# A change to a kernel

A Trainium2 kernel in raw Bass. Each change is traced through the code before it is run; then its result is given, and at the end why.

## The inputs

The reference program's inputs, by name, type and shape:

~~~text
x: float32 [6250, 128]
src: int32 [206250]
dst: int32 [206250]
edge_attr_96: float32 [206250, 96]
L0_gnn_W1l: float32 [128, 128]
L0_gnn_b1l: float32 [128]
L0_gnn_W1r: float32 [128, 128]
L0_gnn_b1r: float32 [128]
L0_gnn_a1: float32 [4, 32]
L0_gnn_c1: float32 [128]
L0_gnn_g1: float32 [128]
L0_gnn_be1: float32 [128]
L0_gnn_W2l: float32 [128, 128]
L0_gnn_b2l: float32 [128]
L0_gnn_W2r: float32 [128, 128]
L0_gnn_b2r: float32 [128]
L0_gnn_a2: float32 [4, 32]
L0_gnn_c2: float32 [128]
L0_gnn_g2: float32 [128]
L0_gnn_be2: float32 [128]
L0_gnn_W3l: float32 [128, 128]
L0_gnn_b3l: float32 [128]
L0_gnn_W3r: float32 [128, 128]
L0_gnn_b3r: float32 [128]
L0_gnn_a3: float32 [1, 128]
L0_gnn_c3: float32 [128]
L0_gnn_g3: float32 [128]
L0_gnn_be3: float32 [128]
L1_gnn_u: float32 [64, 64]
L1_gnn_W1: float32 [288, 256]
L1_gnn_b1: float32 [256]
L1_gnn_gamma: float32 [256]
L1_gnn_beta: float32 [256]
L1_gnn_W2: float32 [256, 128]
L1_gnn_b2: float32 [128]
~~~

## The kernel

This version passes the check below. Parts that the changes do not touch are left out, as marked.

~~~python
import concourse.bass as bass
from concourse import mybir
from contextlib import ExitStack
F32 = mybir.dt.float32
I32 = mybir.dt.int32
BF16 = mybir.dt.bfloat16
ALU = mybir.AluOpType
ACT = mybir.ActivationFunctionType
AX = mybir.AxisListType
P = 128
N_NODES = 6250
N_EDGES = 206250
F = 128
HEADS = 4
# ... lines 15 to 21 left out
BIG = 1e30
TILES = 26
CHUNK = TILES * P
N_CHUNKS = -(-N_EDGES // CHUNK)
E_PAD = N_CHUNKS * CHUNK
LAST_EDGE = N_EDGES - 1 - (N_CHUNKS - 1) * CHUNK
# ... lines 28 to 42 stand in the diff
N_PAD = ROUNDS * NROWS
EMPTY_BASE = N_PAD - P
LAST_P = (N_NODES - (ROUNDS - 1) * NROWS) // NB
assert LAST_P * NB == N_NODES - (ROUNDS - 1) * NROWS
MAX_ITEMS = N_CHUNKS + N_NODES // P
MAX_ITEMS += MAX_ITEMS % 2
MIN_PAIRS, MAX_PAIRS = N_CHUNKS // 2, MAX_ITEMS // 2
assert N_CHUNKS % 2 == 0
XW = F + HEADS
PARTS = 3
M_ALPHA, M_ONE, M_MAX = F, F + HEADS, F + HEADS + 1
MSG = M_MAX + HEADS
# ... lines 55 to 66 stand in the diff
        def sb(name, shape, dt=F32):
            return ctx.enter_context(nc.sbuf_tensor(name, shape, dt))
        def sem(name):
            return ctx.enter_context(nc.semaphore(name))
        def sems(name, n):
            return [sem(f"{name}{i}") for i in range(n)]
        def scratch(name, shape, dt=F32):
            return nc.dram_tensor(name, shape, dt, kind="Internal").ap()
        xl_tab = scratch("xl_tab", (N_PAD, XW))
# ... lines 76 to 79 left out
        ident = sb("ident", [P, P])
        ones = sb("ones", [1, P])
        ones_h = sb("ones_h", [PARTS, P], BF16)
        neg_big = sb("neg_big", [P, 1])
# ... lines 84 to 103 left out
        nwin = sb("nwin", [1, N_CHUNKS])
        zero_row = sb("zero_row", [1, N_CHUNKS])
        tab_row = sb("tab_row", [1, 2, N_CHUNKS])
        lo_f = sb("lo_f", [1, N_CHUNKS])
        pairs_i = sb("pairs_i", [1, 3], I32)
        k_col = sb("k_col", [P, 1])
        past = sb("past", [P, N_CHUNKS + 1])
        own = sb("own", [P, N_CHUNKS])
# ... lines 112 to 122 stand in the diff
        ea = sb("ea", [P, 2, TILES, D_EDGE])
        st_old = sb("st_old", [P, 2, ROW])
        st_new = sb("st_new", [P, 2, ROW])
# ... lines 126 to 130 left out
        neg_dst = sb("neg_dst", [P, 2, TILES])
        dist = sb("dist", [P, 2, 4, P])
        S = sb("S", [P, 2, TILES, P])
        ST = sb("ST", [P, TILES, P])
# ... lines 135 to 156 stand in the diff
        none_pen = sb("none_pen", [P, 1])
        chunk_max = sb("chunk_max", [P, HEADS])
        dmax = sb("dmax", [P, 2, HEADS])
# ... lines 160 to 204 left out
        all_dst = xl_flat[0:2 * N_CHUNKS, XL_FREE:XL_FREE + CHUNK // 2].bitcast(I32)
        all_digit = msg_flat[0:2 * N_CHUNKS, 0:CHUNK // 2].bitcast(I32)
        all_digits = [s_flat[0:2 * N_CHUNKS, S_FREE + w * (CHUNK // 4):S_FREE + (w + 1) * (CHUNK // 4)].bitcast(BF16) for w in range(2)]
        bn = sb("bn", [P, 8, 2])
        bn_sum = sb("bn_sum", [P, 2, 4])
# ... lines 210 to 220 stand in the diff
        eT_ps = flat[0:D_EDGE, 1024:1024 + NROWS]
        lr_ps = PS[:, 3:3 + NB, 0:2 * XW]
        out_ps = [flat[:, q * 1024:q * 1024 + NROWS] for q in range(2)]
# ... lines 224 to 238 left out
        idx_loaded = sems("idx_loaded", 2)
        item_loaded = sems("item_loaded", 2)
# ... lines 241 to 248 stand in the diff
        spread = sem("spread")
        spread_read = sem("spread_read")
        onehotT_done = sem("onehotT_done")
        onehot_done = sems("onehot_done", NG)
        expanded = sems("expanded", NG)
        z_done = sems("z_done", NG)
        logit_done = sems("logit_done", NG)
        logitT_done = sem("logitT_done")
        runs_done = sem("runs_done")
        open_done = sem("open_done")
# ... lines 259 to 265 stand in the diff
        shifted_done = sem("shifted_done")
        alpha_done = sem("alpha_done")
        msg_done = sems("msg_done", NG)
# ... lines 269 to 275 left out
        x_loaded = sems("x_loaded", 2)
        st_loaded = sems("st_loaded", 2)
        n_stored = sems("n_stored", 2)
# ... lines 279 to 291 left out
        fx_loaded = sems("fx_loaded", 2)
# ... lines 293 to 315 left out
        out_stored = sems("out_stored", 2)
# ... lines 317 to 322 left out
        def rounds_of(ap, r):
            return ap[bass.ds(r * NROWS, NROWS), :].rearrange("(p j) f -> p j f", j=NB)
        def over_blocks(ap):
            return ap.unsqueeze(1).to_broadcast([P, NB, ap.shape[1]])
# ... lines 327 to 333 stand in the diff
            def did(self, instruction):
                instruction.then_inc(self.sem, 1)
# ... lines 336 to 340 left out
        def rounds(eng, lags, step):
# ... lines 342 to 345 left out
            pairs = (ROUNDS - lag) // 2
# ... lines 347 to 364 left out
        def _(sp):
            for q in range(2):
                sp.sem_inc(n_stored[q], stored_value)
                sp.sem_inc(out_stored[q], 16)
            with nc.allow_non_contiguous_dma(reason="a few numbers"):
                sp.dma_start(lohi[:, 0, :], dst.rearrange("(a c) t e -> a c (t e)", a=1)[:, :, 0]).then_inc(lohi_in, 16)
                sp.dma_start(lohi[:, 1, 0:N_CHUNKS - 1], dst[0:N_CHUNKS - 1].rearrange("(a c) t e -> a c (t e)", a=1)[:, :, CHUNK - 1]).then_inc(lohi_in, 16)
            sp.dma_start(lohi[:, 1, N_CHUNKS - 1:N_CHUNKS], dst[N_CHUNKS - 1].rearrange("(a t) e -> a (t e)", a=1)[:, LAST_EDGE:LAST_EDGE + 1]).then_inc(lohi_in, 16)
            sp.dma_start(all_dst, dst.rearrange("c t e -> c (t e)").rearrange("c (h e) -> (c h) e", h=2)).then_inc(dst_in, 16)
            for l in range(LAYERS):
# ... lines 375 to 377 left out
                sp.dma_start(att_b[:, l, :], att[l].rearrange("h f -> (h f)").partition_broadcast(P)).then_inc(weights_in, 16)
# ... lines 379 to 404 left out
            pairs = sp.value_load(pairs_i[0:1, 1:2], min_val=MIN_PAIRS, max_val=MAX_PAIRS)
# ... lines 406 to 415 left out
            def node_step(stage, windows):
                width = ROW if stage == 0 else ROW_L
                def step(ahead, behind, made):
                    if ahead:
# ... lines 420 to 425 left out
                        if not behind and ahead[1] == 1:
                            sp.sem_inc(spacer, 1)
                            windows.extend(load_item(q, q, with_window=False) for q in range(2))
                    if made:
                        r, q, use = made
                        sp.wait_ge(n_made, r + (1 + stage * ROUNDS))
                        sp.dma_start(rounds_of(xl_tab, r), n_lr[q][:, :, 0, :]).then_inc(n_stored[q], 16)
                        sp.dma_start(rounds_of(xr_tab, r), n_lr[q][:, :, 1, :]).then_inc(n_stored[q], 16)
                        sp.wait_ge(n_first, r + (1 + stage * ROUNDS))
                        sp.dma_start(rounds_of(state, r)[:, :, 0:width], n_new[:, q, :, 0:width]).then_inc(n_stored[q], 16)
                return step
# ... lines 437 to 452 stand in the diff
                if with_window:
                    load_window(base, q)
                return base
            def load_window(base, q):
                sp.dma_start(xr_w[:, q, :], xr_tab[bass.ds(base, P), :]).then_inc(item_loaded[q], 16)
            def load_attributes(k, q):
                ch = sp.value_load(tab[0:1, bass.ds(2 * k, 1)], min_val=0, max_val=N_CHUNKS - 1)
                sp.dma_start(ea[:, q, :, :].rearrange("p t f -> p (t f)"),
                             edge_attr[bass.ds(ch, 1), :, :].rearrange("a p n -> (a p) n")).then_inc(ea_loaded[q], 16)
# ... lines 462 to 464 left out
            for stage in range(LAYERS):
                first = stage == 0
# ... lines 467 to 477 left out
                with sp.Fori(0, last_pair) as i:
                    for q in range(2):
                        k = 2 * i + q
                        here, ahead = window(k, width), window(k + 1, width)
                        sp.wait_ge(onehot_done[NG - 1], (before + k + 1) * 2)
                        sp.sem_inc(spacer, 1)
                        sp.wait_ge(logit_done[NG - 1], (before + k + 1) * 3)
                        sp.sem_inc(spacer, 1)
# ... lines 486 to 522 left out
        def _(pool):
            pool.memset(ident[:, :], 0.0).then_inc(ident_zero, 1)
# ... lines 525 to 527 left out
            pool.affine_select(out=ident[:, :], in_=ident[:, :], compare_op=ALU.not_equal, fill=1.0, base=0,
                               pattern=[[-1, P]], channel_multiplier=1).then_inc(ident_made, 1)
            pool.wait_ge(table_made, 1)
            pairs = pool.value_load(pairs_i[0:1, 1:2], min_val=MIN_PAIRS, max_val=MAX_PAIRS)
            for stage in range(LAYERS):
                for q in range(2):
                    pool.wait_ge(n_stored[q], stored_value * ((stage + 1) * (ROUNDS // 2) + 1))
                pool.sem_inc(spacer, 1)
# ... lines 536 to 552 stand in the diff
                pe.sem_inc(msg_done[g], 2)
            pe.wait_ge(ones_made, 1)
            pe.wait_ge(setup, SETUP_ROW_STEPS)
            pe.matmul(flat[:, 0:2 * N_CHUNKS], ones[0:1, :], tab_row[:, :, :].rearrange("a w c -> a (w c)"),
                      start=True, stop=True).then_inc(tab_bc, 1)
            pe.wait_ge(table_made, 1)
            pairs = pe.value_load(pairs_i[0:1, 1:2], min_val=MIN_PAIRS, max_val=MAX_PAIRS)
# ... lines 560 to 562 left out
            def transform(stage):
                def step(at):
# ... lines 565 to 570 left out
                    for j in range(NB):
                        last = pe.transpose(hT_ps[:, j * P:(j + 1) * P], n_in[q][:, j, :], ident[:, :])
                    last.then_inc(n_T, 1)
                    pe.wait_ge(n_Tc, v)
                    for j in range(NB):
                        pe.matmul(lr_ps[:, j, :], ones_h[:, :], b_parts[:, stage, :, :].rearrange("a s f -> a (s f)"), start=True, stop=False)
                        last = pe.matmul(lr_ps[:, j, :], n_hT[:, j * P:(j + 1) * P], w_lr[:, stage, :, :].rearrange("p s f -> p (s f)"),
                                         start=False, stop=True)
                    last.then_inc(n_prod, 1)
                return step
            for stage in range(LAYERS):
                rounds(pe, (0,), transform(stage))
                def pe_step(opens, closes, begins):
                    def spread_group(item, g):
# ... lines 585 to 587 left out
                        else:
                            pe.wait_ge(spread_read, v * NG - NG + g)
                        a, n = GROUPS[g][0] * P, len(GROUPS[g]) * P
                        pe.matmul(spread_ps[:, 0:n], digit_w[:, :], digits[:, q, a:a + n], start=True, stop=True).then_inc(spread, 1)
                    def expand(g):
                        q, v, use = opens
                        if g == 0:
                            pe.wait_ge(item_loaded[q], use * (16 * ITEM_DMAS))
                        pe.wait_ge(onehotT_done, v * NG - NG + g + 1)
                        if g >= 2:
                            pe.wait_ge(z_done[g - 2], v)
                        for n, t in enumerate(GROUPS[g]):
                            last = pe.matmul(zp[(q + g) % 2][:, n, :], ST[:, t, :], xr_w[:, q, :], start=True, stop=True)
                        last.then_inc(expanded[g], 1)
                    def close(part):
                        q, v, use = closes
# ... lines 604 to 625 stand in the diff
                        q, v, use = closes
                        pe.wait_ge(onehot_done[g], v * 2)
                        pe.wait_ge(msg_done[g], v + 2)
                        for t in GROUPS[g]:
                            last = pe.matmul(agg_ps, S[:, q, t, :], msg[:, t, :], start=t == 0, stop=t == TILES - 1)
                        if g == NG - 1:
                            last.then_inc(agg_done, 1)
                    if closes:
                        close("rows")
                    for g in range(NG):
# ... lines 636 to 639 left out
                        elif opens and g == 1:
                            spread_group(opens, 3)
                        elif opens:
# ... lines 643 to 652 stand in the diff
                            attribute_sums(range(*EA_CUTS[g:g + 2]))
                        if closes:
                            for m in SUMS_AT.get(g - 1, ()):
# ... lines 656 to 659 left out
                pipeline(pe, stage, pairs, last_pair, pe_step)
            pe.wait_ge(consts_in, 16 * CONST_DMAS)
            for h in range(2):
                last = pe.matmul(PS[:, 4, h:h + 1], w1_u[:, h * P:(h + 1) * P], u_col[:, :], start=True, stop=True)
            last.then_inc(hid_bias, 1)
            pe.wait_ge(hid_b, 1)
            def hidden_products(at):
# ... lines 667 to 671 left out
                for j in range(NB):
                    last = pe.transpose(eT_ps[:, j * P:(j + 1) * P], n_e[:, j, :], ident[:, :])
                last.then_inc(e_T, 1)
                pe.wait_ge(e_Tc, v)
                for h in range(2):
                    for m in range(2):
                        cut = slice(m * (NROWS // 2), (m + 1) * (NROWS // 2))
                        pe.matmul(PS[:, 4 + 2 * h + m, 0:NROWS // 2], w1_x[:, h * P:(h + 1) * P], n_hT[:, cut], start=True, stop=False)
                        last = pe.matmul(PS[:, 4 + 2 * h + m, 0:NROWS // 2], w1_e[:, h * P:(h + 1) * P], n_eT[:, cut], start=False, stop=True)
                last.then_inc(hid_ps, 1)
            rounds(pe, (0,), hidden_products)
            def out_products(at, behind):
# ... lines 684 to 689 left out
                for j in range(NB):
                    pe.matmul(out_ps[q][:, j * F:(j + 1) * F], ones_h[:, :], b2_parts[:, :], start=True, stop=False)
                    for h in range(2):
                        last = pe.matmul(out_ps[q][:, j * F:(j + 1) * F], hid_relu[q][:, h, j * P:(j + 1) * P], w2_s[:, h, :],
                                         start=False, stop=h == 1)
                last.then_inc(out_mm, 1)
            rounds(pe, (0, 2), out_products)
        @block.scalar
        def _(act):
            act.wait_ge(table_made, 1)
            pairs = act.value_load(pairs_i[0:1, 1:2], min_val=MIN_PAIRS, max_val=MAX_PAIRS)
            last_pair = act.value_load(pairs_i[0:1, 2:3], min_val=MIN_PAIRS - 1, max_val=MAX_PAIRS - 1)
            def squares_of(y, c):
                for j in range(NB):
                    last = act.activation(n_junk[:, j, :], y[:, j, :], ACT.Square, bias=c[:, 1, j:j + 1], accum_out=c[:, 2, j:j + 1])
# ... lines 705 to 729 left out
            for stage in range(LAYERS):
# ... lines 731 to 733 left out
                def act_step(opens, closes, begins):
                    def onehot(g):
                        q, v, use = opens
                        n = len(GROUPS[g])
                        if g == 0:
                            act.wait_ge(item_loaded[q], use * (16 * ITEM_DMAS))
                            act.wait_ge(negdst_done, v)
                        for m, t in enumerate(GROUPS[g]):
                            last = act.activation(dist[:, (q + g) % 2, m, :], node_row[:, q, :], ACT.Abs, bias=neg_dst[:, q, t:t + 1])
                        last.then_inc(onehot_done[g], 1)
                        act.wait_ge(onehot_done[g], v * 2 - 1)
                        act.activation(S[:, q, GROUPS[g][0]:GROUPS[g][0] + n, :], dist[:, (q + g) % 2, 0:n, :], ACT.Relu, bias=1.0, scale=-1.0)\
# ... lines 746 to 758 stand in the diff
                        n = len(GROUPS[g]) * P
                        act.wait_ge(spread, done)
                        if g >= 2:
                            act.wait_ge(onehotT_done, done - 2)
                        act.activation(distT[:, (q + g) % 2, 0:n], spread_ps[:, 0:n], ACT.Abs, bias=neg_node[:, q:q + 1]).then_inc(spread_read, 1)
                        act.wait_ge(spread_read, done)
                        act.activation(ST[:, GROUPS[g][0]:GROUPS[g][-1] + 1, :].rearrange("p t n -> p (t n)"), distT[:, (q + g) % 2, 0:n], ACT.Relu,
                                       bias=1.0, scale=-1.0).then_inc(onehotT_done, 1)
# ... lines 767 to 771 left out
                    if closes:
                        act.wait_ge(shifted_done, closes[1])
# ... lines 774 to 784 left out
                    if closes:
                        act.wait_ge(dmax_done, closes[1])
# ... lines 787 to 790 left out
            def last_step(ahead, behind, before):
# ... lines 792 to 800 left out
                if before:
                    r = before[0]
                    act.wait_ge(hid_ps, r + 1)
                    for h in range(2):
                        for m in range(2):
                            last = act.activation(hid[h][:, bass.ds(r * NROWS + m * (NROWS // 2), NROWS // 2)],
                                                  PS[:, 4 + 2 * h + m, 0:NROWS // 2], ACT.Identity, bias=bn[:, 0, h:h + 1])
                    last.then_inc(hid_done, 1)
# ... lines 809 to 823 left out
            for m, (to, part) in enumerate(parts):
                if m:
                    act.wait_ge(half_done, m)
                act.activation(to, part(1), ACT.Identity, accum_out=bn_sum[:, 1, m:m + 1]).then_inc(half_done, 1)
            act.wait_ge(mu_done, 1)
            for h in range(2):
                for m in range(3):
                    if h or m:
                        act.wait_ge(sq_done, 3 * h + m)
                    to, part = parts[m]
# ... lines 834 to 838 left out
            def out_step(ahead, behind):
                if ahead:
# ... lines 841 to 843 left out
                    for h in range(2):
                        last = act.activation(hid_relu[q][:, h, :], hid[h][:, bass.ds(r * NROWS, NROWS)], ACT.Relu,
                                              bias=bn[:, 6, h:h + 1], scale=bn[:, 5, h:h + 1])
                    last.then_inc(act_done, 1)
# ... lines 848 to 855 left out
        def _(dve):
            ch = Chain(dve, setup)
            dve.memset(ones[:, :], 1.0).then_inc(ones_made, 1)
# ... lines 859 to 878 left out
            ch.link(dve.reduce_sum(item_f[:, 1:2], own[:, :], axis=AX.X))
            ch.link(dve.scalar_tensor_tensor(item_f[:, 1:2], k_col[:, 0:1], float(P), item_f[:, 1:2], ALU.mult, ALU.add))
            ch.link(dve.tensor_scalar(item_f[:, 2:3], past[:, N_CHUNKS:N_CHUNKS + 1], -1.0, 1.0, ALU.mult, ALU.add))
            ch.link(dve.tensor_tensor(out=item_i[:, 0:1], in0=item_f[:, 0:1], in1=item_f[:, 2:3], op=ALU.mult))
            ch.link(dve.tensor_scalar(item_f[:, 3:4], item_f[:, 1:2], -float(EMPTY_BASE), item_f[:, 2:3], ALU.add, ALU.mult))
            ch.link(dve.tensor_scalar(item_i[:, 1:2], item_f[:, 3:4], float(EMPTY_BASE), None, ALU.add))
            dve.memset(row_pen[:, :], 0.0)
            dve.memset(neg_big[:, :], -BIG)
# ... lines 887 to 892 stand in the diff
            last_pair = dve.value_load(pairs_i[0:1, 2:3], min_val=MIN_PAIRS - 1, max_val=MAX_PAIRS - 1)
            dve.wait_ge(dst_in, 16)
# ... lines 895 to 913 left out
            for whole, parts in ((b_lr.rearrange("a l s f -> a (l s f)"), b_parts[:, :, :, :].rearrange("a l s f -> a (l s f)")),
                                 (b2_r[:, :], b2_parts[:, :])):
                rest, left, part = whole, b_rest[:, 0:whole.shape[1]], b_cut[:, 0:whole.shape[1]]
# ... lines 917 to 931 left out
            def variance_of(c, sq_sem, v, var_sem):
                dve.wait_ge(sq_sem, v)
                dve.tensor_scalar(c[:, 3, :], c[:, 2, :], 1.0 / F, EPS, ALU.mult, ALU.add).then_inc(var_sem, 1)
            def normalized(n, to, y, c, std_sem, v):
                dve.wait_ge(std_sem, v)
                n.link(dve.reciprocal(c[:, 5, :], c[:, 4, :]))
                for j in range(NB):
                    last = dve.tensor_scalar(to(j), y[:, j, :], c[:, 1, j:j + 1], c[:, 5, j:j + 1], ALU.add, ALU.mult)
# ... lines 940 to 957 left out
            def loop_logits(stage, at):
# ... lines 959 to 972 left out
                dve.tensor_tensor(out=n_new[:, q, :, 0:HEADS], in0=n_m[:, :, :], in1=lr[:, :, 1, F:XW], op=ALU.add).then_inc(n_made, 1)
# ... lines 974 to 982 left out
                return step
            def edge_step(stage, opens, closes, begins):
# ... lines 985 to 990 stand in the diff
                    q, v, use = opens
# ... lines 992 to 1002 stand in the diff
                    q, v, use = opens
                    n = len(GROUPS[g])
                    dve.wait_ge(z_done[g], v)
                    dve.scalar_tensor_tensor(am[:, (q + g) % 2, 0:n, :], z[:, (q + g) % 2, 0:n, 0:F], 0.0,
                                             att_relu[:, stage, :].unsqueeze(1).to_broadcast([P, n, F]), ALU.max, ALU.mult)\
# ... lines 1008 to 1018 left out
                def add_linear(g):
                    q, v, use = opens
                    a, n = GROUPS[g][0], len(GROUPS[g])
                    dve.wait_ge(logit_done[g], v * 3 - 1)
                    if stage < LAYERS - 1:
                        part = relu_logit[:, a * HEADS:(a + n) * HEADS].rearrange("p (t h) -> p t h", h=HEADS)
                    else:
                        part = relu_logit[:, a:a + n].unsqueeze(2).to_broadcast([P, n, HEADS])
                    dve.tensor_tensor(out=by_tile(logit[:, q, :])[:, a:a + n, :], in0=part, in1=z[:, (q + g) % 2, 0:n, F:XW],
# ... lines 1028 to 1041 stand in the diff
                def runs():
                    q, v, use = closes
                    dve.wait_ge(logitT_done, v)
                    dve.wait_ge(flag_done[4], v)
                    dve.tensor_tensor_scan(run_up[:, :], row_pen[:, 0:P], lt_ps, -BIG, ALU.add, ALU.max)
                    dve.tensor_tensor_scan(run_down[:, ::-1], row_pen[:, 1:P + 1][:, ::-1], lt_ps[:, ::-1], -BIG, ALU.add, ALU.max)\
# ... lines 1048 to 1068 stand in the diff
                    dve.wait_ge(segmaxT_done, v)
                    dve.tensor_tensor(out=shifted[:, :].rearrange("p (t h) -> p t h", h=HEADS), in0=by_tile(logit[:, q, :]),
                                      in1=by_tile(mb_ps), op=ALU.subtract).then_inc(shifted_done, 1)
                    dve.tensor_tensor(out=msg[:, :, M_MAX:MSG], in0=by_tile(mb_ps),
                                      in1=seg_last[:, :].unsqueeze(2).to_broadcast([P, TILES, HEADS]), op=ALU.mult)
                def message(g):
                    q, v, use = closes
# ... lines 1076 to 1078 left out
                    dve.tensor_tensor(out=msg[:, a:a + n, 0:F].rearrange("p t (h f) -> p t h f", h=HEADS),
                                      in0=xl_g[:, q, a:a + n, 0:F].rearrange("p t (h f) -> p t h f", h=HEADS),
                                      in1=msg[:, a:a + n, M_ALPHA:M_ONE].unsqueeze(3).to_broadcast([P, n, HEADS, F // HEADS]),
                                      op=ALU.mult).then_inc(msg_done[g], 1)
                def new_max():
# ... lines 1084 to 1087 left out
                    dve.tensor_scalar(none_pen[:, :], some[:, :], -1.0, BIG, ALU.add, ALU.mult).then_inc(merge_step, 1)
                    dve.wait_ge(merge_step, v * 4 - 2)
                    dve.tensor_scalar(chunk_max[:, :], agg_ps[:, M_MAX:MSG], none_pen[:, 0:1], None, ALU.add).then_inc(merge_step, 1)
# ... lines 1091 to 1096 left out
                def new_state():
                    q, v, use = closes
                    dve.wait_ge(rescale_done, v)
                    for w, (row, f) in enumerate(((st_old[:, q, C_ACC:C_CNT], rescale[:, 0, :]), (agg_ps[:, 0:F + HEADS], rescale[:, 1, :]))):
# ... lines 1101 to 1103 left out
                        last = dve.tensor_tensor(out=scaled[:, w, F:F + HEADS], in0=row[:, F:F + HEADS], in1=f, op=ALU.mult)
                    last.then_inc(scaled_done, 1)
# ... lines 1106 to 1109 left out
                    dve.tensor_tensor(out=st_new[:, q, C_ACC:C_CNT], in0=scaled[:, 0, :], in1=scaled[:, 1, :], op=ALU.add).then_inc(item_done, 1)
# ... lines 1111 to 1151 left out
            dve.tensor_tensor(out=bn[:, 0, :], in0=PS[:, 4, 0:2], in1=cols1[:, 0, :], op=ALU.add).then_inc(hid_b, 1)
# ... lines 1153 to 1192 left out
            dve.tensor_scalar(bn[:, 3, :], bn[:, 2, :], 1.0 / N_NODES, EPS, ALU.mult, ALU.add).then_inc(bn_var, 1)
# ... lines 1194 to 1197 left out
            dve.tensor_tensor(out=bn[:, 6, :], in0=bn[:, 2, :], in1=cols1[:, 2, :], op=ALU.add).then_inc(bn_done, 1)
# ... lines 1199 to 1217 left out
def kernel(**inputs):
# ... lines 1219 to 1223 left out
    def given(name, a):
        arrays[name] = np.ascontiguousarray(a)
        return nc.dram_tensor(name, a.shape, mybir.dt.from_np(a.dtype), kind="ExternalInput").ap()
    def padded(a, rows, value):
        a = np.asarray(a)
        return np.concatenate([a, np.full((rows - a.shape[0],) + a.shape[1:], value, a.dtype)])
    def by_partition(flat):
        return flat.reshape((N_CHUNKS, TILES, P) + flat.shape[1:]).swapaxes(1, 2)
# ... lines 1232 to 1240 stand in the diff
    }
    for key, name in _LAYER.items():
        args[key] = [given(f"{key}{l}", np.asarray(inputs["L0_gnn_" + name.format(l + 1)])) for l in range(LAYERS)]
    for key in _LAST:
        args[key] = given("last_" + key, np.asarray(inputs["L1_gnn_" + key]))
    args["out"] = nc.dram_tensor("out", (N_NODES, F), F32, kind="ExternalOutput").ap()
    gnn_program(nc, **args)
    r = run_bass_kernel_spmd(nc, [arrays], core_ids=[0])
    return r.results[0]["out"]
~~~

## The check

Each version is built for the chip and then run in the instruction-level simulator with its race detector on. The run must end, and the outputs must be finite and agree with the reference within bounds. A version can fail by a data race, a semaphore race, a deadlock, NaN or inf, wrong values, a read of memory that it has not written, or a refusal by the build. The simulator fills memory that was never written with NaN and refuses most reads of bytes that still belong to an earlier tile. The race detector takes semaphore waits and drains, with what follows from them, as order. Queue order serves between TensorE's matmuls and transposes, except in the row-tile case below; on another engine it does not order a compute instruction's write after an earlier compute instruction's read, whatever the distance. It also counts as data races, when nothing orders them, two engines on one PSUM bank and 32-partition quadrant, reads included; two matmuls from different row tiles of one tiling mode into one bank and quadrant; and two Pool instructions in which different Q7 cores both read or both write the same 16 partitions, the cores being counted from each operand's start partition. A wait on an engine's compute instruction covers its earlier compute instructions. Most reads of SBUF or PSUM bytes last written under another tensor's name are refused, padding included.

## Change 1, to the kernel above

~~~diff
--- before.py
+++ after.py
@@ -28,15 +28,11 @@
 NO_NODE = 100000
 GROUPS = [range(a, min(a + 4, TILES)) for a in range(0, TILES, 4)]
 NG = len(GROUPS)
-PACE = 5
-PAUSES = range(PACE, TILES, PACE)
-STEPS = sorted({PACE * b - 1 for b in range(1, len(PAUSES) + 1)} | {g[-1] + 1 for g in GROUPS})
-SETS = [range(a, b) for a, b in zip([0] + STEPS[:-1], STEPS)]
-SET_OF = [m for m, tiles in enumerate(SETS) for t in tiles]
-PAUSE_FOR = {t: [m for m, tiles in enumerate(SETS) if max(t - PACE - 1, 0) <= tiles[-1] < t - 1] for t in PAUSES}
 SUMS_AT = {2: (0,), 3: (1, 2), 4: (3, 4), 5: (5, 6)}
 EA_CUTS = (0, 4, 9, 16, TILES)
 LH = TILES * HEADS
+SQ = 32
+LP = SQ * HEADS
 NB = 5
 NROWS = NB * P
 ROUNDS = -(-(N_NODES + P) // NROWS)
@@ -55,12 +51,12 @@
 C_ACC, C_DEN, C_CNT, C_EA = HEADS, HEADS + F, 2 * HEADS + F, 2 * HEADS + F + 1
 ROW_L = C_CNT
 ROW = C_EA + D_EDGE
-ITEM_DMAS = 6 + HEADS
+ITEM_DMAS = 4
 XL_FREE = NB * 5 * XW
 S_FREE = TILES * P
 DIGIT = 128
 SETUP_ROW_STEPS = 8
-def gnn_program(nc, x, src_t, dst_t, next_t, dst, edge_attr, node_id, Wl, bl, Wr, br, att, c, g, be,
+def gnn_program(nc, x, edges_t, dst_rows, dst, edge_attr, node_id, Wl, bl, Wr, br, att, c, g, be,
                 u, W1, b1, gamma, beta, W2, b2, out):
     ctx = ExitStack()
     with ctx:
@@ -112,11 +108,9 @@
         item_f = sb("item_f", [P, 4])
         item_i = sb("item_i", [P, 2], I32)
         tab = sb("tab", [1, MAX_ITEMS * 2], I32)
-        idx = sb("idx", [P, 2, TILES], I32)
-        dst_e = sb("dst_e", [P, 2, TILES], I32)
-        dst_next = sb("dst_next", [P, 2, TILES], I32)
-        dst_r = sb("dst_r", [LH, 2, P], I32)
-        tile_ends = sb("tile_ends", [1, 2, TILES, 2], I32)
+        edges = sb("edges", [P, 2, 3, TILES], I32)
+        idx, dst_e, dst_next = edges[:, :, 0, :], edges[:, :, 1, :], edges[:, :, 2, :]
+        dst_r = sb("dst_r", [LP, 2, P], I32)
         node_row = sb("node_row", [P, 2, P])
         xr_w = sb("xr_w", [P, 2, XW])
         xl_g = sb("xl_g", [P, 2, TILES, XW])
@@ -135,22 +129,25 @@
         z = sb("z", [P, 2, 4, XW])
         am = sb("am", [P, 2, 4, F])
         relu_logit = sb("relu_logit", [P, LH])
-        logit = sb("logit", [P, 2, LH])
+        logit = sb("logit", [P, 2, LP])
         seg_last = sb("seg_last", [P, TILES])
-        row_eq = sb("row_eq", [LH, P])
-        row_pen = sb("row_pen", [LH, P + 1])
-        tile_eq = sb("tile_eq", [1, TILES + 1])
-        tile_one = sb("tile_one", [1, TILES])
-        through = sb("through", [1, 2, TILES])
-        through_pen = sb("through_pen", [1, 2, LH])
-        enter_pen = sb("enter_pen", [1, 2, LH])
-        run_up = sb("run_up", [LH, P])
-        run_down = sb("run_down", [LH, P])
-        open_max = sb("open_max", [1, 2, LH + 2])
-        carry = sb("carry", [1, 2, LH])
-        carry_col = sb("carry_col", [LH, 2])
-        up = sb("up", [LH, P])
-        seg_max = sb("seg_max", [LH, P])
+        row_eq = sb("row_eq", [LP, P])
+        row_pen = sb("row_pen", [LP, P + 1])
+        ends = sb("ends", [P, 2, SQ])
+        ends_T = sb("ends_T", [P, 2, SQ])
+        tile_eq = sb("tile_eq", [P, TILES + 1])
+        tile_one = sb("tile_one", [P, TILES])
+        through = sb("through", [P, 2, TILES])
+        through_pen = sb("through_pen", [P, 2, TILES])
+        enter_pen = sb("enter_pen", [P, 2, TILES])
+        run_up = sb("run_up", [LP, P])
+        run_down = sb("run_down", [LP, P])
+        run_T = sb("run_T", [P, 2, SQ])
+        open_max = sb("open_max", [P, 2, TILES + 2])
+        carry = sb("carry", [P, 2, SQ])
+        carry_T = sb("carry_T", [P, 2, SQ])
+        up = sb("up", [LP, P])
+        seg_max = sb("seg_max", [LP, P])
         shifted = sb("shifted", [P, LH])
         msg = sb("msg", [P, TILES, MSG])
         some = sb("some", [P, 1])
@@ -210,11 +207,9 @@
         PS = ctx.enter_context(nc.psum_tensor("PS", [P, 8, 512], F32))
         flat = PS[:, :, :].rearrange("p b n -> p (b n)")
         zp = [flat[:, b * 1024:(b + 1) * 1024].rearrange("p (t f) -> p t f", t=4)[:, :, 0:XW] for b in range(2)]
-        lt_ps = PS[0:LH, 4, 0:P]
+        lt_ps = PS[:, 4, 0:P]
         spread_ps = PS[:, 7, :]
-        mb_ps = PS[:, 4, 128:128 + LH]
-        open_ps = [PS[0:1, 4, 232 + d * LH:232 + (d + 1) * LH] for d in range(2)]
-        carry_ps = PS[0:LH, 4, 440:442]
+        mb_ps = PS[:, 4, P:P + LP]
         agg_ps = PS[:, 5, 0:MSG]
         ea_ps = PS[:, 6, 0:D_EDGE]
         hT_ps = flat[:, 0:NROWS]
@@ -241,8 +236,8 @@
         ea_loaded = sems("ea_loaded", 2)
         state_loaded = sems("state_loaded", 2)
         state_stored = sem("state_stored")
-        gathered = sems("gathered", len(SETS) - 1)
-        last_gathered = sems("last_gathered", 2)
+        most_gathered = sems("most_gathered", NG - 1)
+        gathered = [sems(f"gathered{q}_", NG) for q in range(2)]
         spacer = sem("spacer")
         negdst_done = sem("negdst_done")
         flag_done = sems("flag_done", 5)
@@ -259,7 +254,6 @@
         openmax_done = sem("openmax_done")
         carry_done = sem("carry_done")
         carryT_done = sem("carryT_done")
-        carrycol_done = sem("carrycol_done")
         up_done = sem("up_done")
         segmax_done = sem("segmax_done")
         segmaxT_done = sem("segmaxT_done")
@@ -327,7 +321,7 @@
         def over_features(ap, n=F):
             return ap.unsqueeze(2).to_broadcast([P, NB, n])
         def by_tile(ap):
-            return ap.rearrange("p (h t) -> p t h", h=HEADS)
+            return ap.rearrange("p (h t) -> p t h", h=HEADS)[:, 0:TILES, :]
         class Chain:
             def __init__(self, eng, step_sem, base=0):
                 self.eng, self.sem, self.base, self.n = eng, step_sem, base, 0
@@ -437,16 +431,8 @@
             def load_item(k, q, with_window=True):
                 ch = sp.value_load(tab[0:1, bass.ds(2 * k, 1)], min_val=0, max_val=N_CHUNKS - 1)
                 base = sp.value_load(tab[0:1, bass.ds(2 * k + 1, 1)], min_val=0, max_val=EMPTY_BASE)
-                def edges(a):
-                    return a[bass.ds(ch, 1), :, :].rearrange("a p t -> (a p) t")
-                sp.dma_start(idx[:, q, :], edges(src_t)).then_inc(idx_loaded[q], 16)
-                sp.dma_start(dst_e[:, q, :], edges(dst_t)).then_inc(item_loaded[q], 16)
-                sp.dma_start(dst_next[:, q, :], edges(next_t)).then_inc(item_loaded[q], 16)
-                rows = dst[bass.ds(ch, 1), :, :]
-                for h in range(HEADS):
-                    sp.dma_start(dst_r[h * TILES:(h + 1) * TILES, q, :], rows.rearrange("a t e -> (a t) e")).then_inc(item_loaded[q], 16)
-                with nc.allow_non_contiguous_dma(reason="first and last of each tile"):
-                    sp.dma_start(tile_ends[:, q, :, :], rows[:, :, 0:P:P - 1]).then_inc(item_loaded[q], 16)
+                sp.dma_start(edges[:, q, :, :].rearrange("p w t -> p (w t)"), edges_t[bass.ds(ch, 1), :, :].rearrange("a p n -> (a p) n")).then_inc(idx_loaded[q], 16)
+                sp.dma_start(dst_r[:, q, :], dst_rows[bass.ds(ch, 1), :, :].rearrange("a r e -> (a r) e")).then_inc(item_loaded[q], 16)
                 sp.dma_start(digits[:, q, :], digit_tab[:, bass.ds(ch, 1), :].rearrange("w a e -> w (a e)")).then_inc(item_loaded[q], 16)
                 nodes = node_id[bass.ds(base, P)]
                 sp.dma_start(node_row[:, q, :], nodes.rearrange("(a p) -> a p", a=1).to_broadcast([P, P])).then_inc(item_loaded[q], 16)
@@ -536,17 +522,16 @@
                 with pool.Fori(0, pairs) as i:
                     for q in range(2):
                         pool.wait_ge(idx_loaded[q], (pairs * stage + i + 1) * 16)
-                        v = pairs * (2 * stage) + 2 * i + (q + 1)
-                        for t in range(TILES):
-                            for m in PAUSE_FOR.get(t, ()):
-                                pool.wait_ge(gathered[m], v * (16 * len(SETS[m])))
+                        for g, tiles in enumerate(GROUPS):
+                            pool.wait_ge(msg_done[g], pairs * (2 * stage) + 2 * i + (q + 1))
+                            pool.sem_inc(spacer, 1)
+                            if g:
+                                pool.wait_ge(most_gathered[g - 1], (pairs * (2 * stage) + 2 * i + (q + 1)) * (16 * (len(GROUPS[g - 1]) - 1)))
                                 pool.sem_inc(spacer, 1)
-                            if t % 4 == 0:
-                                pool.wait_ge(msg_done[t // 4], v)
-                                pool.sem_inc(spacer, 1)
-                            pool.indirect_dma_start(xl_g[:, q, t, :], None, xl_tab[:, :],
-                                                    bass.IndirectOffsetOnAxis(idx[:, q, t:t + 1], 0))\
-                                .then_inc(last_gathered[q] if SET_OF[t] == len(SETS) - 1 else gathered[SET_OF[t]], 16)
+                            for t in tiles:
+                                pool.indirect_dma_start(xl_g[:, q, t, :], None, xl_tab[:, :],
+                                                        bass.IndirectOffsetOnAxis(idx[:, q, t:t + 1], 0))\
+                                    .then_inc(gathered[q][g] if g == NG - 1 or t == tiles[-1] else most_gathered[g], 16)
         @block.tensor
         def _(pe):
             for g in range(NG):
@@ -604,22 +589,15 @@
                         if part == "rows":
                             pe.wait_ge(logit_done[NG - 1], v * 3)
                             pe.transpose(lt_ps, logit[:, q, :], ident[:, :]).then_inc(logitT_done, 1)
-                        if part == "open":
-                            pe.wait_ge(runs_done, v)
-                            pe.matmul(open_ps[0], run_up[:, P - 1:P], ident[0:LH, 0:LH], start=True, stop=True)
-                            pe.matmul(open_ps[1], run_down[:, 0:1], ident[0:LH, 0:LH], start=True, stop=True).then_inc(open_done, 1)
-                        if part == "carry":
-                            pe.wait_ge(carry_done, v)
-                            pe.matmul(carry_ps[:, 0:1], carry[:, 0, :], ones[:, 0:1], start=True, stop=True)
-                            pe.matmul(carry_ps[:, 1:2], carry[:, 1, :], ones[:, 0:1], start=True, stop=True).then_inc(carryT_done, 1)
                         if part == "max":
                             pe.wait_ge(segmax_done, v)
-                            pe.transpose(mb_ps, seg_max[:, :], ident[0:LH, 0:LH]).then_inc(segmaxT_done, 1)
+                            pe.transpose(mb_ps, seg_max[:, :], ident[:, :]).then_inc(segmaxT_done, 1)
                     def attribute_sums(tiles):
                         q, v, use = closes
                         if tiles[0] == 0:
                             pe.wait_ge(ea_loaded[q], use * 16)
                             pe.wait_ge(onehot_done[NG - 1], v * 2)
+                            pe.wait_ge(runs_done, v)
                         for t in tiles:
                             pe.matmul(ea_ps, S[:, q, t, :], ea[:, q, t, :], start=t == 0, stop=t == TILES - 1)
                     def sums(g):
@@ -643,10 +621,6 @@
                             expand(g)
                             if g + 2 < NG:
                                 spread_group(opens, g + 2)
-                        if closes and g == 0:
-                            close("open")
-                        if closes and g == 1:
-                            close("carry")
                         if closes and g == 2:
                             close("max")
                         if closes and stage == 0 and g + 1 < len(EA_CUTS):
@@ -746,13 +720,11 @@
                             .then_inc(onehot_done[g], 1)
                     def penalties():
                         act.wait_ge(flag_done[0], opens[1])
-                        act.activation(row_pen[:, 1:P], row_eq[:, 1:P], ACT.Identity, bias=neg_big[0:LH, :], scale=BIG)
+                        act.activation(row_pen[:, 1:P], row_eq[:, 1:P], ACT.Identity, bias=neg_big[:, :], scale=BIG)
                         act.wait_ge(flag_done[3], opens[1])
                         for d in range(2):
-                            for pen, flag in ((enter_pen, tile_eq[:, d:d + TILES]), (through_pen, through[:, d, :])):
-                                last = act.activation(pen[:, d, :].rearrange("a (h t) -> a h t", h=HEADS),
-                                                      flag.unsqueeze(1).to_broadcast([1, HEADS, TILES]), ACT.Identity, bias=neg_big[0:1, :], scale=BIG)
-                        last.then_inc(flag_done[4], 1)
+                            act.activation(enter_pen[:, d, :], tile_eq[:, d:d + TILES], ACT.Identity, bias=neg_big[:, :], scale=BIG)
+                        act.activation(through_pen[:, :, :], through[:, :, :], ACT.Identity, bias=neg_big[:, :], scale=BIG).then_inc(flag_done[4], 1)
                     def onehotT(item, g):
                         q, v, use = item
                         done = v * NG - NG + g + 1
@@ -887,6 +859,8 @@
             dve.tensor_scalar(neg_p[:, :], k_col[:, :], -1.0, None, ALU.mult)
             dve.memset(tile_eq[:, :], 0.0)
             dve.memset(open_max[:, :, :], -BIG)
+            dve.memset(carry[:, :, :], 0.0)
+            dve.memset(logit[:, :, :].rearrange("p a (h t) -> p a h t", h=HEADS)[:, :, :, TILES:SQ], 0.0)
             dve.tensor_scalar(digit_w[:, :], k_col[0:2, 0:1].to_broadcast([2, P]), 1.0 - DIGIT, float(DIGIT), ALU.mult, ALU.add).then_inc(table_made, 1)
             dve.wait_ge(table_made, 1)
             pairs = dve.value_load(pairs_i[0:1, 1:2], min_val=MIN_PAIRS, max_val=MAX_PAIRS)
@@ -985,6 +959,8 @@
                 def prepare():
                     q, v, use = begins
                     dve.wait_ge(item_loaded[q], use * (16 * ITEM_DMAS))
+                    dve.sem_inc(spacer, 1)
+                    dve.wait_ge(idx_loaded[q], use * 16)
                     dve.tensor_tensor(out=neg_node[:, q:q + 1], in0=neg_p[:, :], in1=node_row[:, q, 0:1], op=ALU.subtract)
                     dve.tensor_scalar(neg_dst[:, q, :], dst_e[:, q, :], -1.0, None, ALU.mult).then_inc(negdst_done, 1)
                 def add_transforms(g):
@@ -992,11 +968,9 @@
                     a, n = GROUPS[g][0], len(GROUPS[g])
                     dve.wait_ge(expanded[g], v)
                     if g < NG - 1:
-                        for m in sorted({SET_OF[t] for t in GROUPS[g]}):
-                            dve.wait_ge(gathered[m], v * (16 * len(SETS[m])))
-                            dve.sem_inc(spacer, 1)
-                    else:
-                        dve.wait_ge(last_gathered[q], use * (16 * n))
+                        dve.wait_ge(most_gathered[g], v * (16 * (n - 1)))
+                        dve.sem_inc(spacer, 1)
+                    dve.wait_ge(gathered[q][g], use * (16 if g < NG - 1 else 16 * n))
                     dve.tensor_tensor(out=z[:, (q + g) % 2, 0:n, :], in0=zp[(q + g) % 2][:, 0:n, :], in1=xl_g[:, q, a:a + n, :],
                                       op=ALU.add).then_inc(z_done[g], 1)
                 def relu_att(g):
@@ -1028,14 +1002,17 @@
                                       op=ALU.add).then_inc(logit_done[g], 1)
                 def flags():
                     q, v, use = opens
-                    first, last = tile_ends[:, q, :, 0], tile_ends[:, q, :, 1]
                     dve.tensor_tensor(out=row_eq[:, 1:P], in0=dst_r[:, q, 1:P], in1=dst_r[:, q, 0:P - 1], op=ALU.is_equal).then_inc(flag_done[0], 1)
                     dve.tensor_tensor(out=seg_last[:, :], in0=dst_e[:, q, :], in1=dst_next[:, q, :], op=ALU.not_equal).then_inc(flag_done[1], 1)
-                    dve.tensor_tensor(out=tile_eq[:, 1:TILES], in0=first[:, 1:TILES], in1=last[:, 0:TILES - 1], op=ALU.is_equal)
-                    dve.tensor_tensor(out=tile_one[:, :], in0=first, in1=last, op=ALU.is_equal).then_inc(flag_done[2], 1)
+                    dve.tensor_copy(ends[:, :, :], dst_r[:, q, 0:P:P - 1].unsqueeze(2).to_broadcast([P, 2, SQ])).then_inc(flag_done[2], 1)
+                    dve.wait_ge(flag_done[2], v * 3 - 2)
+                    dve.transpose(ends_T[:, :, :].rearrange("p a t -> p (a t)"), ends[:, :, :].rearrange("p a t -> p (a t)")).then_inc(flag_done[2], 1)
+                    dve.wait_ge(flag_done[2], v * 3 - 1)
+                    dve.tensor_tensor(out=tile_eq[:, 1:TILES], in0=ends_T[:, 0, 1:TILES], in1=ends_T[:, 1, 0:TILES - 1], op=ALU.is_equal)
+                    dve.tensor_tensor(out=tile_one[:, :], in0=ends_T[:, 0, 0:TILES], in1=ends_T[:, 1, 0:TILES], op=ALU.is_equal).then_inc(flag_done[2], 1)
                     dve.wait_ge(flag_done[1], v)
                     dve.tensor_scalar(seg_last[:, TILES - 1:TILES], seg_last[:, TILES - 1:TILES], ident[:, P - 1:P], None, ALU.max)
-                    dve.wait_ge(flag_done[2], v)
+                    dve.wait_ge(flag_done[2], v * 3)
                     for d in range(2):
                         w = dve.tensor_tensor(out=through[:, d, :], in0=tile_eq[:, d:d + TILES], in1=tile_one[:, :], op=ALU.mult)
                     w.then_inc(flag_done[3], 1)
@@ -1048,21 +1025,24 @@
                         .then_inc(runs_done, 1)
                 def carries():
                     q, v, use = closes
+                    dve.wait_ge(runs_done, v)
+                    dve.transpose(run_T[:, 0, :], run_up[:, P - SQ:P])
+                    dve.transpose(run_T[:, 1, :], run_down[:, 0:SQ]).then_inc(open_done, 1)
                     dve.wait_ge(open_done, v)
-                    dve.tensor_tensor_scan(open_max[:, 0, 1:LH + 1], through_pen[:, 0, :], open_ps[0], -BIG, ALU.add, ALU.max)
-                    dve.tensor_tensor_scan(open_max[:, 1, 1:LH + 1][:, ::-1], through_pen[:, 1, :][:, ::-1], open_ps[1][:, ::-1], -BIG,
+                    dve.tensor_tensor_scan(open_max[:, 0, 1:TILES + 1], through_pen[:, 0, :], run_T[:, 0, 0:TILES], -BIG, ALU.add, ALU.max)
+                    dve.tensor_tensor_scan(open_max[:, 1, 1:TILES + 1][:, ::-1], through_pen[:, 1, :][:, ::-1], run_T[:, 1, 0:TILES][:, ::-1], -BIG,
                                            ALU.add, ALU.max).then_inc(openmax_done, 1)
                     dve.wait_ge(openmax_done, v)
-                    dve.tensor_tensor(out=carry[:, 0, :], in0=open_max[:, 0, 0:LH], in1=enter_pen[:, 0, :], op=ALU.add)
-                    dve.tensor_tensor(out=carry[:, 1, :], in0=open_max[:, 1, 2:LH + 2], in1=enter_pen[:, 1, :], op=ALU.add).then_inc(carry_done, 1)
+                    dve.tensor_tensor(out=carry[:, 0, 0:TILES], in0=open_max[:, 0, 0:TILES], in1=enter_pen[:, 0, :], op=ALU.add)
+                    dve.tensor_tensor(out=carry[:, 1, 0:TILES], in0=open_max[:, 1, 2:TILES + 2], in1=enter_pen[:, 1, :], op=ALU.add).then_inc(carry_done, 1)
+                    dve.wait_ge(carry_done, v)
+                    dve.transpose(carry_T[:, :, :].rearrange("p a t -> p (a t)"), carry[:, :, :].rearrange("p a t -> p (a t)")).then_inc(carryT_done, 1)
                 def maxima():
                     q, v, use = closes
                     dve.wait_ge(carryT_done, v)
-                    dve.tensor_copy(carry_col[:, :], carry_ps).then_inc(carrycol_done, 1)
-                    dve.wait_ge(carrycol_done, v)
-                    dve.tensor_tensor_scan(up[:, :], row_pen[:, 0:P], lt_ps, carry_col[:, 0:1], ALU.add, ALU.max).then_inc(up_done, 1)
+                    dve.tensor_tensor_scan(up[:, :], row_pen[:, 0:P], lt_ps, carry_T[:, 0, SQ - 1:SQ], ALU.add, ALU.max).then_inc(up_done, 1)
                     dve.wait_ge(up_done, v)
-                    dve.tensor_tensor_scan(seg_max[:, ::-1], row_pen[:, 1:P + 1][:, ::-1], up[:, ::-1], carry_col[:, 1:2], ALU.add, ALU.max)\
+                    dve.tensor_tensor_scan(seg_max[:, ::-1], row_pen[:, 1:P + 1][:, ::-1], up[:, ::-1], carry_T[:, 1, 0:1], ALU.add, ALU.max)\
                         .then_inc(segmax_done, 1)
                 def shift():
                     q, v, use = closes
@@ -1232,9 +1212,9 @@
     dst = padded(inputs["dst"], E_PAD + 1, NO_NODE)
     args = {
         "x": given("x", padded(inputs["x"], N_PAD, 0)),
-        "src_t": given("src_t", by_partition(padded(inputs["src"], E_PAD, 0))),
-        "dst_t": given("dst_t", by_partition(dst[0:E_PAD])),
-        "next_t": given("next_t", by_partition(dst[1:E_PAD + 1])),
+        "edges_t": given("edges_t", np.stack([by_partition(padded(inputs["src"], E_PAD, 0)), by_partition(dst[0:E_PAD]),
+                                              by_partition(dst[1:E_PAD + 1])], axis=2).reshape(N_CHUNKS, P, 3 * TILES)),
+        "dst_rows": given("dst_rows", np.tile(np.pad(dst[0:E_PAD].reshape(N_CHUNKS, TILES, P), ((0, 0), (0, SQ - TILES), (0, 0))), (1, HEADS, 1))),
         "dst": given("dst", dst[0:E_PAD].reshape(N_CHUNKS, TILES, P)),
         "edge_attr": given("edge_attr", by_partition(padded(inputs["edge_attr_96"], E_PAD, 0)).reshape(N_CHUNKS, P, TILES * D_EDGE)),
         "node_id": given("node_id", np.arange(N_PAD, dtype=np.float32)),
~~~

### Trace

1. Hunks, in order.
 - Constants: PACE/SETS go; SQ=32, LP=128 come. ITEM_DMAS 10 → 4; arguments become edges_t, dst_rows.
 - SBUF: `edges` [P,2,3,26] replaces idx, dst_e, dst_next; tile_ends goes; dst_r, row_eq, row_pen, runs, up, seg_max widen to 128 partitions; tile_eq, pens, open_max, carry widen to 128 partitions and narrow in columns; ends, ends_T, run_T, carry_T are new; logit becomes [P,2,128].
 - PSUM bank 4: lt_ps takes all partitions, mb_ps columns 128:256; open_ps and carry_ps go.
 - Semaphores: most_gathered (6), gathered[q][g] (14); carrycol_done goes.
 - by_tile cuts 32 to 26. load_item issues fewer DMAs. Pool gather loop changed.
 - PE: "open" and "carry" removed, runs_done wait in attribute_sums. ACT penalties on P rows.
 - DVE: two memsets, prepare, add_transforms, flags, carries, maxima.
 - Host arrays.

2. ITEM_DMAS. item_loaded[q] now receives dst_r, digits, node_row and, from load_window, xr_w: 4. The old count was dst_e, dst_next, 4 of dst_r, tile_ends, digits, node_row, xr_w = 10. Both counts agree with their constants.

3. Is dst_e read before it lands? `edges` signals idx_loaded[q]. prepare has `dve.wait_ge(idx_loaded[q], use * 16)` before neg_dst reads dst_e; one increment of 16 comes per item and q. flags runs for the item as `opens`, after its turn as `begins`, so it is covered. The Pool waits the same semaphore before using idx. Overwriting: SP waits `logit_done[NG-1], (before+k+1)*3` in the pair loop; logit needs z, z needs every gather of the item, so the idx reads are over. The stage-start prefetch guard is partly left out.

4. Gather counts. GROUPS are six of 4 and one of 2. For g<6, tiles 0..2 of the group add 48 to most_gathered[g] and the fourth adds 16 to gathered[q][g]. Group 6 adds 32 to gathered[q][6]. DVE waits v*48 and use*16, or use*32 for g=6: v=1 gives 48/16/32, v=2 (q=1, use 1) 96/16/32, v=3 (q=0, use 2) 144/32/64. These match.
 Can item v+1 fill a wait for item v on the shared most_gathered? Pool at g≥1 waits most_gathered[g-1] ≥ v*48; g=1..6 covers indices 0..5 all inside item v, before item v+1 begins. Intermediate counts never release a wait.
 gathered[q][g] is next incremented by item v+2, issued after `msg_done[g]` ≥ v+2. Two come from PE's initial increment, so message(v) must be done, which follows the DVE's wait. No mixing, and xl_g reuse is guarded by the same wait.

5. Does dropping the pauses overfill the software ring? At t=4 tiles 0..2 have completed; then tiles 3..7 may be in flight, five, against six in the old scheme (tile 4 through 9 around t=9). Counting formally uncovered last tiles, at most about a dozen gathers of 128 rows. The Trainium skill's hang page gives a carveout of 16 KiB per partition; a dozen gathers are about 1,600 descriptors of 16 B per side, 25 KiB over 16 partitions. It fits.

6. flags. `ends[p,a,t]` = dst_r[p, 0 or 127]; slice 0:128:127 gives two columns. The Trainium skill says the VectorE transpose works as independent 32×32 blocks. So ends_T[32h+r, a, c] = dst_r[32h+c, end a]: every row of quadrant h has the ends of tiles c. Host dst_rows places tile t of head h at partition 32h+t, rows 26..31 zero. tile_eq[1:26] = first[1..25] against last[0..24]; columns 0 and 26 stay 0 from the memset. I32 to F32 is exact for 100000.
 flag_done[2] rises three times: waits 3v-2, 3v-1, 3v each precede the dependent read. Next-item overwrites: ends was read by the transpose covered at 3v-1; ends_T by the compares covered at 3v. Closed.

7. Pens. ACT waits flag_done[3], which covers through and the earlier tile_eq. Each enter_pen[:, d, :] takes tile_eq[:, d:d+26]; through_pen takes both directions at once. BIG*1-BIG is 0. Whether flags(v+1) follows carries(v) lies in left-out call order, which this diff does not alter.

8. logit padding. Columns 26..31 of each head are never written by add_linear. Would PE's transpose read NaN? `dve.memset(... [:, :, :, TILES:SQ], 0.0)` covers both q and four heads, under the name logit, before table_made, and PE waits a later DVE increment, logit_done. lt_ps then has finite rows at 26..31; row_eq there is 1, pen 0, value 0.

9. carries. run_T[32h+r,0,c] = run_up[32h+c, 96+r]; the wanted column 127 sits at r=31. run_T[32h+r,1,c] = run_down[32h+c, r]; column 0 sits at r=0. Scans use 26 columns along each row.
 Forward: open_max[:,0,t+1] for tile t; carry[0][t] = open_max[t] + enter_pen[0][t], t=0 reads the -BIG cell. Backward: carry[1][t] = open_max[t+2]+enter_pen[1][t], t=25 reads index 27, the -BIG cell of a width of 28.
 carry_T[32h+t,0,31] = carry[32h+31,0,t], matching `carry_T[:, 0, SQ - 1:SQ]`; carry_T[32h+t,1,0] = carry[32h,1,t], matching `[:, 1, 0:1]`. Other rows hold shifted values that nobody uses, about -2e30 at worst, finite. carry columns 26..31 come from the 0.0 memset.

10. Same-engine hazards in carries. run_up read after wait runs_done; run_T after open_done; open_max after openmax_done; carry after carry_done; carry_T after carryT_done in maxima. The write-after-read side: run_up's reader is covered by open_done, run_T's by openmax_done, open_max's by carry_done, carry's by carryT_done. carry_T's second reader, the seg_max scan, is covered when shift waits segmaxT_done, since PE waits segmax_done first. All SBUF inputs start at partition 0, so no quadrant mismatch; each scan has at most one PSUM tensor.

11. PE without "open" and "carry". Waits gone: runs_done at g=0, carry_done at g=1. Does a later PE write lean on them? ea_ps in bank 6 overwrites what DVE read for the previous item: `pe.wait_ge(runs_done, v)` now stands in attribute_sums before tile 0, at the same g. agg_ps waits msg_done v+2. The next bank-4 write after "rows" is "max", after segmax_done, which covers the three lt_ps scans. In stage 1 attribute_sums is not called, but neither is ea_ps written. No wait is left without an incrementer: open_done, carry_done and carryT_done are now raised by DVE before its own waits.

12. Shapes and space. lt_ps [128,128] from [128,128]; mb_ps ends at column 256, within the bank. shifted and M_MAX read by_tile cut to 26, matching shifted's 104. SBUF shrinks: the removed columns exceed the four new 256-byte tensors. Semaphores grow by 20-12=8; the full sum is left out. Host stack on axis 2 gives [chunk, P, 3, 26], matching edges. The local `edges(a)` helper is gone, so the name is not shadowed.

13. Weighing. No fault was found. The riskiest new access is PE's read of the padded logit columns together with the scalar column of carry_T; the logit memset and the block index algebra, with `dve.wait_ge(carryT_done, v)`, close them. What remains is left-out call order and the exact acceptance of a [128,64] block transpose. The forecast is that the version passes.

Verdict before the run: it passes the check (chance of passing: 84 in 100).

### Result

The version passed the check. It also gave the right result on a Trainium2 chip.

## Why change 1 passed

A near version failed with a data race:

~~~text
PsumBankConflict: PSUM bank conflict (core 0): PE WRITE(PS) and the earlier DVE READ(PS) both use PSUM bank 6, partitions 0-31, and nothing orders them: the earlier instruction is DVE instruction #235 and engine PE is only synchronized with DVE instructions through #229.
Prior Instruction I-6815 : DVE TensorTensor out=[dt.float32@st_new_set+137:[[466, 128], [1, 96]]] in=[dt.float32@st_old_set+137:[[466, 128], [1, 96]], dt.float32@PS_set+3072:[[4096, 128], [1, 96]]] op=AluOpType.add 
[cut]
~~~

From that version to this one:

~~~diff
--- before.py
+++ after.py
@@ -598,4 +598,5 @@
                             pe.wait_ge(ea_loaded[q], use * 16)
                             pe.wait_ge(onehot_done[NG - 1], v * 2)
+                            pe.wait_ge(runs_done, v)
                         for t in tiles:
                             pe.matmul(ea_ps, S[:, q, t, :], ea[:, q, t, :], start=t == 0, stop=t == TILES - 1)
~~~

The easiest break is bank 6. `attribute_sums` writes `ea_ps` while DVE's `new_state` for the previous item may still be reading it.

The earlier kernel kept these apart through `close("open")`. Its `pe.wait_ge(runs_done, v)` stood in front of the attribute sums at g=0. The change moves that transposition to DVE and deletes the block. Neither `ea_loaded` nor `onehot_done[NG - 1]` says anything about DVE's last reads.

The version puts `pe.wait_ge(runs_done, v)` in `attribute_sums` before the tile 0 matmul. A wait on an engine's compute instruction covers its earlier compute instructions, so `runs` of item v carries DVE's previous `new_state` with it. That call order is left out.

The near version lacks only this line. Its message names a PE write and a DVE read of bank 6, partitions 0-31. The read is #235, the add into `st_new_set+137` from `PS_set+3072`. Here 137 is `C_EA` and 3072 is the start of bank 6, so it is the `ea_ps` read. PE was synchronized only through #229.

The deciding rule is the check's bank and quadrant rule. The Trainium skill's PSUM page gives the same hazard for the chip, where `PSUM_COLLISION` is raised. The near version on a chip: not run.

The trace in hindsight. The forecast was right. Step 11 decided it: it listed the waits removed with "open" and "carry", and found `runs_done` standing again before the `ea_ps` matmuls.

Step 5 is false in "at most about a dozen gathers". Counted by their own semaphores alone, six fourth tiles and the last two per item stay uncovered by Pool's own waits, 8, and `msg_done` lets two items overlap. With group 5 just issued, the later item has five fourth tiles and that group's four uncovered, 9, so by that count 17 stay uncovered at a stage's second item: 2,176 descriptors, 34 KiB per side, about 2.1 KiB per partition over 16. Step 1 is false in a detail: `tile_eq` widens to 128 partitions but keeps its 27 columns.

The recounts of 4 item DMAs, thresholds 48/16/32, and 20-12=8 semaphores hold. Steps 3, 7 and 11 rest partly on left-out call order. The pass settles that order for the checker, and the build's acceptance of the [128,64] block transpose.

To carry over. When a change removes a consumer block from an engine's queue, list its waits and ask which later PSUM writes on that engine relied on them, including writes to banks the block itself never touched.
